# A change to a kernel

A Trainium2 kernel in raw Bass. Each change is traced through the code before it is run; then its result is given, and at the end why.

## The inputs

From the reference program:

~~~python
kernel_name = 'mk_adaln_d1_jaxref_r8_2db6c0'
_drawn_inputs = setup_inputs
def setup_inputs(seed: int=0):
    np.random.seed(seed)
    _w = jnp.asarray
    def _L0_attn_setup():
        import jax, jax.numpy as jnp
        import numpy as np
        BH = 32
        BW = 32
        key = jax.random.key(seed)
        k1, k2, k3, k4 = jax.random.split(key, 4)
        B, S, K, N = (2, 256, 512, 512)
        data = jax.random.normal(k1, (B, S, K), dtype=jnp.float32)
        weight = jax.random.normal(k2, (N, K), dtype=jnp.float32) * 0.02
        bias = jax.random.normal(k3, (N,), dtype=jnp.float32) * 0.02
        Nb, Kb = (N // BH, K // BW)
        block_on = jax.random.uniform(k4, (Nb, Kb)) < 0.3
        mask = jnp.repeat(jnp.repeat(block_on, BH, axis=0), BW, axis=1).astype(jnp.int32)
        return {'data': data, 'mask': mask, 'weight': weight, 'bias': bias}
    _L0_attn_in = _L0_attn_setup()
    def _L0_ffn_setup():
        import jax, jax.numpy as jnp
        import numpy as np
        DIM = 512
        HID = 1376
        R = 16
        SCALING = 32.0 / 16.0
        def _lora_linear(x, w, a, b):
            base = jnp.einsum('bsd,od->bso', x, w)
            low = jnp.einsum('bsr,or->bso', jnp.einsum('bsd,rd->bsr', x, a), b)
            return base + low * SCALING
        key = jax.random.key(seed)
        ks = jax.random.split(key, 10)
        s_in = 1.0 / np.sqrt(DIM)
        s_hid = 1.0 / np.sqrt(HID)
        return {'x': jax.random.normal(ks[0], (4, 256, DIM), jnp.float32), 'w1': jax.random.normal(ks[1], (HID, DIM), jnp.float32) * s_in, 'w3': jax.random.normal(ks[2], (HID, DIM), jnp.float32) * s_in, 'w2': jax.random.normal(ks[3], (DIM, HID), jnp.float32) * s_hid, 'lora_A1': jax.random.normal(ks[4], (R, DIM), jnp.float32) * s_in, 'lora_B1': jax.random.normal(ks[5], (HID, R), jnp.float32) * 0.02, 'lora_A3': jax.random.normal(ks[6], (R, DIM), jnp.float32) * s_in, 'lora_B3': jax.random.normal(ks[7], (HID, R), jnp.float32) * 0.02, 'lora_A2': jax.random.normal(ks[8], (R, HID), jnp.float32) * s_hid, 'lora_B2': jax.random.normal(ks[9], (DIM, R), jnp.float32) * 0.02}
    _L0_ffn_in = _L0_ffn_setup()
    _L0_c = _w((lambda *s: np.random.randn(*s).astype(np.float32) * 0.05)(2, 512))
    _L0_wmod = _w((lambda *s: np.random.randn(*s).astype(np.float32) * 0.05)(512, 6 * 512) * 512 ** (-0.5))
    _d = {'L0_attn_data': _L0_attn_in['data'], 'L0_attn_mask': _L0_attn_in['mask'], 'L0_attn_weight': _L0_attn_in['weight'], 'L0_attn_bias': _L0_attn_in['bias'], 'L0_ffn_w1': _L0_ffn_in['w1'], 'L0_ffn_w3': _L0_ffn_in['w3'], 'L0_ffn_w2': _L0_ffn_in['w2'], 'L0_ffn_lora_A1': _L0_ffn_in['lora_A1'], 'L0_ffn_lora_B1': _L0_ffn_in['lora_B1'], 'L0_ffn_lora_A3': _L0_ffn_in['lora_A3'], 'L0_ffn_lora_B3': _L0_ffn_in['lora_B3'], 'L0_ffn_lora_A2': _L0_ffn_in['lora_A2'], 'L0_ffn_lora_B2': _L0_ffn_in['lora_B2'], 'L0_c': _L0_c, 'L0_wmod': _L0_wmod}
    _x0 = _d['L0_attn_data']
    _d['L0_attn_data'] = jax.random.normal(jax.random.fold_in(jax.random.key(seed), 1), (2, 512, 512), dtype=_x0.dtype)
    del _x0
    return _d
def setup_inputs(seed=0):
    import zlib
    import numpy as np
    out = dict(_drawn_inputs(seed))
    spreads = {}
    factors = {'L0_attn_bias': 8.0}
    for name, (base, spread) in spreads.items():
        noise = np.random.default_rng([zlib.crc32(name.encode()), seed]).standard_normal(out[name].shape)
        drawn = base * np.exp(spread * noise) if base else spread * noise
        out[name] = jnp.asarray(drawn.astype(out[name].dtype))
    for name, factor in factors.items():
        out[name] = (out[name] * factor).astype(out[name].dtype)
    return out
~~~

## The kernel

This version passes the check below. Parts that the changes do not touch are left out, as marked.

~~~python
from contextlib import ExitStack
import numpy as np
import concourse.bass as bass
from concourse import mybir
P = 128
ALU = mybir.AluOpType
ACT = mybir.ActivationFunctionType
AX = mybir.AxisListType
F32 = mybir.dt.float32
F32R = mybir.dt.float32r
I32 = mybir.dt.int32
B, S, D, HID, R = 2, 512, 512, 1376, 16
# ... lines 13 to 16 left out
KT = D // P
T = S // P
TILES = B * T
NORMS = 2 * TILES
HT = -(-HID // P)
WIDTH = [min(P, HID - j * P) for j in range(HT)]
NB = D // BLOCK
HALF = D // 2
SLOTS = 4
# ... lines 26 to 28 left out
QUAD = 32
SHIFT_A, SCALE_A, GATE_A, SHIFT_F, SCALE_F, GATE_F = range(6)
# ... lines 31 to 36 left out
LORA_CUTS = [(LORA_B13, LORA_B13 + 2 * P), (LORA_A13, LORA_A2 + P), (LORA_B2, LORA_B13),
             (LORA_B13 + 2 * P, LORA_A13), (LORA_A2 + P, LORA_COLS)]
LORA_A = (1, 4)
# ... lines 40 to 46 stand in the diff
X1_POOL = (1, 3, 4, 5, 6, 7)
X2_POOL = (0, 1, 2, T, T + 2)
STEP_TURN = {3: 0, 4: 1, 5: 2, 6: 3}
# ... lines 50 to 56 stand in the diff
            jobs.append(("turn", STEP_TURN[s]))
    return jobs
SIDE_JOBS = side_jobs()
SIDE = {job: n for n, job in enumerate(SIDE_JOBS)}
def build(nc, x, mask, weight, bias, ffn, lora, c, wmod_a, wmod, identity, consts, out):
    x_rows = x.rearrange("(b p t) d -> b p t d", b=B, p=P)
    out_rows = out.rearrange("b (p t) d -> b p t d", p=P)
    wmod_rows = wmod.rearrange("(k p) n -> p k n", p=P)
    with ExitStack() as ctx:
        def sb(name, shape, dt=F32, at=ctx):
            return at.enter_context(nc.sbuf_tensor(name, shape, dt))
        def sem(name):
            return ctx.enter_context(nc.semaphore(name))
        xt = sb("xt", [P, B, T, D])
        ht_hi = [sb(f"ht_hi{b}", [P, KT, S], F32R) for b in range(B)]
        ht_lo = [sb(f"ht_lo{b}", [P, KT, S], F32R) for b in range(B)]
        work = sb("work", [P, T, D])
# ... lines 74 to 78 left out
        gates_f = sb("gates_f", [P, HALF])
        parts = sb("parts", [P, LORA_COLS], F32R)
        b13 = sb("b13", [P, 2, P], F32R)
        shift = sb("shift", [P, 2, KT, B])
        one_plus = sb("one_plus", [P, 2, KT, B])
        stats = sb("stats", [P, 2, 6])
# ... lines 85 to 91 stand in the diff
                up_hi.append(sb(f"w13_hi{j}", [P, KT, 2, WIDTH[j]], F32R, at))
                up_lo.append(sb(f"w13_lo{j}", [P, KT, 2, WIDTH[j]], F32R, at))
                down_hi.append(sb(f"w2_hi{j}", [P, D], F32R, at))
# ... lines 95 to 97 left out
        with ExitStack() as early:
            mask_sb = sb("mask_sb", [P, KT, D], I32, at=early)
            wa = sb("wa", [P, KT, D], at=early)
            mask_part = sb("mask_part", [P, KT * NB], at=early)
            block_on = sb("block_on", [P, KT * NB], at=early)
            ct = sb("ct", [P, KT, B], at=early)
            silu_c = sb("silu_c", [P, KT, 2, QUAD], at=early)
            bias_raw = sb("bias_raw", [QUAD + 1, D], at=early)
            mod_rows = sb("mod_rows", [P, HALF], at=early)
            gates_a = sb("gates_a", [P, HALF], at=early)
# ... lines 108 to 114 left out
            const = sb("const", [P, CONST_COLS], at=early)
            lora_raw = sb("lora_raw", [P, LORA_RAW], at=early)
            ident = sb("ident", [P, P], at=early)
        weight_tiles(range(EARLY_TILES, HT), ctx)
        mid = [wa[:, t] for t in range(T)]
        gate_row_a = [mask_sb[:, b].bitcast(F32) for b in range(B)]
        acc = [ctx.enter_context(nc.psum_tensor(f"acc{t}", [P, D], F32)) for t in range(T)]
        up_a = ctx.enter_context(nc.psum_tensor("up_a", [P, S], F32))
        up_b = ctx.enter_context(nc.psum_tensor("up_b", [P, S], F32))
        side = [ctx.enter_context(nc.psum_tensor(f"side{n}", [P, 512], F32)) for n in range(2)]
        c_loaded = sem("c_loaded")
        const_loaded = sem("const_loaded")
        ident_loaded = sem("ident_loaded")
        bias_loaded = sem("bias_loaded")
        x_loaded = [[sem(f"x_loaded{b}_{t}") for t in range(T)] for b in range(B)]
# ... lines 130 to 132 left out
        wmod_ga_loaded = sem("wmod_ga_loaded")
        wmod_f_loaded = sem("wmod_f_loaded")
        wmod_gf_loaded = sem("wmod_gf_loaded")
# ... lines 136 to 144 left out
        half_on_ready = sem("half_on_ready")
        parts_high_ready = sem("parts_high_ready")
        parts_ready = sem("parts_ready")
        mask_summed = sem("mask_summed")
        mask_out = sem("mask_out")
        block_on_ready = sem("block_on_ready")
# ... lines 151 to 154 left out
        col_a_ready = sem("col_a_ready")
        mod_out = sem("mod_out")
        mod_rows_ready = sem("mod_rows_ready")
        cols_out = sem("cols_out")
        cols_ready = sem("cols_ready")
        gate_out = sem("gate_out")
# ... lines 161 to 166 stand in the diff
        exponent_ready = sem("exponent_ready")
        variance_ready = sem("variance_ready")
        rstd_ready = sem("rstd_ready")
        centre_ready = sem("centre_ready")
        normed = sem("normed")
        normed_by_act = sem("normed_by_act")
        turned = sem("turned")
        h_ready = sem("h_ready")
# ... lines 175 to 178 left out
        attn_gated = sem("attn_gated")
        x1_by_pool = sem("x1_by_pool")
        x1_by_dve = sem("x1_by_dve")
        b13_ready = sem("b13_ready")
        merge_out = sem("merge_out")
        merged = sem("merged")
# ... lines 185 to 199 left out
        def weight_parts(r):
            j, n = divmod(r, 3)
            if n < 2:
                half = slice(n * KT // 2, (n + 1) * KT // 2)
                src = raw[:, r % SLOTS, 0:KT * WIDTH[j]].rearrange("p (k m n) -> p k m n", k=KT // 2, m=2)
                return src, up_hi[j][:, half], up_lo[j][:, half]
            return raw[0:WIDTH[j], r % SLOTS], down_hi[j][0:WIDTH[j]], down_lo[j][0:WIDTH[j]]
        def lora_place(n):
# ... lines 208 to 218 stand in the diff
        def x1_done(n):
            by_pool = sum(m in X1_POOL for m in range(n + 1))
            return (x1_by_pool, by_pool) if n in X1_POOL else (x1_by_dve, n + 1 - by_pool)
        def x2_done(n):
# ... lines 223 to 229 stand in the diff
                row = (2 * b + half) * QUAD
                queue.dma_start(dst[:, half * HALF:(half + 1) * HALF],
                                (gates_a, gates_f)[n][row:row + 1].unsqueeze(1).broadcast_to([1, P, HALF])
                                ).then_inc(gate_row_loaded[n][b], 16)
        block = ctx.enter_context(nc.Block())
        @block.sync
        def _(sp):
            def load_x(b):
                for t in range(T):
                    sp.dma_start(xt[:, b, t], x_rows[b, :, t]).then_inc(x_loaded[b][t], 16)
# ... lines 240 to 242 left out
            def load_lora(n):
                lo, hi = LORA_CUTS[n]
                if n == LORA_EARLY:
                    sp.wait_ge(parts_ready, LORA_EARLY)
                sp.dma_start(lora_place(n), lora[:, lo:hi]).then_inc(lora_loaded[n], 16)
            def load_mod(lo, hi, loaded):
                sp.dma_start(wmod_sb[:, :, (lo - GATE_A) * D:(hi - GATE_A) * D], wmod_rows[:, :, lo * D:hi * D]
                             ).then_inc(loaded, 16)
            load_x(0)
            for k in range(KT):
                sp.dma_start(wmod_a_sb[:, k], wmod_a[k]).then_inc(wmod_a_loaded[k], 16)
# ... lines 254 to 262 stand in the diff
                    load_lora(2)
                elif r == 4:
                    for n in range(LORA_EARLY, len(LORA_CUTS)):
# ... lines 266 to 269 left out
            for b in range(B):
                sp.wait_ge(*((down_gated, T) if b else (gates_ready, 2)))
                load_gates(sp, 1, b)
            for n in range(TILES):
                sp.wait_ge(*x2_done(n))
                sp.dma_start(out_rows[n // T, :, n % T], xt[:, n // T, n % T]).then_inc(stored, 16)
            sp.wait_ge(stored, 16 * TILES)
        @block.gpsimd
        def _(pool):
            nc.gpsimd.memset(silu_c[:], 0.0).then_inc(silu_c_cleared, 1)
# ... lines 280 to 282 left out
            def root(n, count):
# ... lines 284 to 288 left out
                nc.gpsimd.tensor_tensor(rstd[:, at], rstd[:, at], exponent[:, 0:count], ALU.pow
                                        ).then_inc(rstd_ready, count)
            def low(q):
                i, k = divmod(q, KT)
                b, _ = PASSES[i]
                pool.wait_ge(high_ready, q + 1)
                if q < CHUNKS:
                    pool.wait_ge(h_ready, q + 1)
                    src, tile = hbuf[:, q % 2], (slice(None), k)
                else:
                    src = work[:, k].rearrange("p (k s) -> p k s", k=KT)
                    tile = (slice(None), slice(None), slice(k * P, (k + 1) * P))
                nc.gpsimd.tensor_tensor(ht_lo[b][tile], src, f32(ht_hi[b][tile]), ALU.subtract
                                        ).then_inc(low_by_pool, 1)
            def spread(j):
                w = WIDTH[j]
                pool.wait_ge(parts_ready, 1 if j < 2 else len(LORA_CUTS))
                pool.wait_ge(half_on_ready, 1)
                if j:
                    pool.wait_ge(merge_out, 3 * (j - 1) + 2)
                for n in range(2):
                    nc.gpsimd.tensor_scalar(b13[:, n, 0:w],
                                            f32(parts[:, LORA_B13 + j * P:LORA_B13 + j * P + w]),
                                            half_on[:, n:n + 1], None, ALU.mult).then_inc(b13_ready, 1)
            def add_x1(n):
                b, t = divmod(n, T)
                pool.wait_ge(attn_gated, n + 1)
                nc.gpsimd.tensor_tensor(xt[:, b, t], mid[n % T], xt[:, b, t], ALU.add).then_inc(x1_by_pool, 1)
            def add_x2(n):
                b, t = divmod(n, T)
                pool.wait_ge(down_gated, n + 1)
                nc.gpsimd.tensor_tensor(xt[:, b, t], work[:, t], xt[:, b, t], ALU.add).then_inc(x2_by_pool, 1)
# ... lines 321 to 323 left out
            pool.wait_ge(rstd_ready, 2)
            pool.wait_ge(bias_high_ready, 2)
            nc.gpsimd.tensor_tensor(bias_parts[QUAD:QUAD + 1], bias_raw[QUAD:QUAD + 1],
# ... lines 327 to 353 stand in the diff
            spread(6)
            low(13)
            spread(7)
            low(14)
            spread(8)
            low(15)
            spread(9)
            spread(10)
# ... lines 362 to 365 left out
        def _(act):
            act.dma_start(ident[:], identity).then_inc(ident_loaded, 16)
            act.dma_start(ct[:], c).then_inc(c_loaded, 16)
            act.dma_start(const[:], consts).then_inc(const_loaded, 16)
            for row in range(2):
                act.dma_start(bias_raw[row * QUAD:row * QUAD + 1], bias[row:row + 1]).then_inc(bias_loaded, 16)
            act.wait_ge(c_loaded, 16)
            act.wait_ge(silu_c_cleared, 1)
            nc.scalar.activation(silu_c[:, :, 0, 0:B], ct[:], ACT.Silu).then_inc(silu_c_ready, 1)
            nc.scalar.activation(silu_c[:, :, 1, 0:1], ct[:, :, 1:2], ACT.Silu).then_inc(silu_c_ready, 1)
            act.wait_ge(bias_loaded, 32)
            act.wait_ge(bias_cleared, 1)
            for row in range(2):
                at = slice(row * QUAD, row * QUAD + 1)
# ... lines 380 to 391 stand in the diff
                return shift[:, second, k, b:b + 1], one_plus[:, second, k, b:b + 1]
            def high(q):
                i, k = divmod(q, KT)
                b, second = PASSES[i]
                act.wait_ge(turned, q + 1)
                if second:
                    act.wait_ge(cols_ready, 1)
                    act.wait_ge(attn_out, T * (b + 1))
                else:
                    act.wait_ge(col_a_ready, k + 1)
                bias_col, scale = columns_of(q)
                nc.scalar.activation(ht_hi[b][:, k], turn_bank(q)[:], ACT.Identity, bias=bias_col, scale=scale
                                     ).then_inc(high_ready, 1)
            def whole(q):
                act.wait_ge(high_ready, q + 1)
                if q >= 2:
                    act.wait_ge(*low_done(q - 2))
                bias_col, scale = columns_of(q)
                nc.scalar.activation(hbuf[:, q % 2], turn_bank(q)[:], ACT.Identity, bias=bias_col, scale=scale
                                     ).then_inc(h_ready, 1)
            def modulate_tile(t):
                b, second = PASSES[3]
                act.wait_ge(turned, CHUNKS + t + 1)
                act.wait_ge(cols_ready, 1)
                src = side[SIDE[("turn", t)] % 2]
                for k in range(KT):
                    last = nc.scalar.activation(
                        work[:, t, k * P:(k + 1) * P], src[:, k * P:(k + 1) * P], ACT.Identity,
                        bias=shift[:, second, k, b:b + 1], scale=one_plus[:, second, k, b:b + 1])
                last.then_inc(h_ready, 1)
                act.wait_ge(h_ready, CHUNKS + t + 1)
                act.wait_ge(attn_out, TILES)
                nc.scalar.activation(ht_hi[b][:, :, t * P:(t + 1) * P], work[:, t].rearrange("p (k s) -> p k s", k=KT),
                                     ACT.Copy).then_inc(high_ready, 1)
            def weight_high(r):
                act.wait_ge(merged, r + 1)
                src, dst, _ = weight_parts(r)
                nc.scalar.activation(dst, src, ACT.Copy).then_inc(w_high_ready, 1)
            def gate_abs(n):
                act.wait_ge(gate_out, n + 1)
                if n:
                    act.wait_ge(gates_ready, 1)
                nc.scalar.activation(g[:, 0:HALF], gate_bank(n)[:, 0:HALF], ACT.Abs, scale=2.0
                                     ).then_inc(gate_abs_ready, 1)
            def lora_high(n):
                lo, hi = LORA_CUTS[n]
                act.wait_ge(lora_loaded[n], 16)
                nc.scalar.activation(parts[:, lo:hi], lora_place(n), ACT.Copy).then_inc(parts_high_ready, 1)
# ... lines 440 to 445 stand in the diff
            high(1)
            masked_weight_high(1)
            whole(1)
            masked_weight_high(2)
            high(2)
# ... lines 451 to 478 stand in the diff
                more = s + 1 < HT
                act.wait_ge(h1_out, s + 1)
                if s:
                    act.wait_ge(g_low_ready, s)
                else:
                    act.wait_ge(gates_ready, 2)
                nc.scalar.activation(g[0:w], up_a[0:w], ACT.Silu).then_inc(silu_ready, 1)
                if s == 0:
                    for n in range(LORA_EARLY, len(LORA_CUTS)):
                        lora_high(n)
# ... lines 489 to 492 left out
                nc.scalar.activation(g_hi[s % 2][0:w], g[0:w], ACT.Copy).then_inc(g_high_ready, 1)
# ... lines 494 to 498 left out
        def _(dve):
            nc.vector.memset(f32(ht_lo[1][:, 0]), 1.0).then_inc(warm_ready, 1)
            def moment(n):
                i, t = divmod(n, T)
# ... lines 503 to 509 left out
                nc.vector.bn_stats(stats[:, n % 2], xt[:, b, t]).then_inc(stats_ready, 1)
                dve.wait_ge(stats_ready, n + 1)
                nc.vector.bn_aggr(moments[:, n], stats[:, n % 2]).then_inc(moments_ready, 1)
            def norm(n):
                i, t = divmod(n, T)
                b, _ = PASSES[i]
                dve.wait_ge(rstd_ready, n + 1)
                if i:
# ... lines 518 to 527 stand in the diff
                dve.wait_ge(high_ready, q + 1)
                dve.wait_ge(h_ready, q + 1)
                nc.vector.tensor_tensor(ht_lo[b][:, k], hbuf[:, q % 2], f32(ht_hi[b][:, k]), ALU.subtract
                                        ).then_inc(low_by_dve, 1)
            def columns_a(k):
                dve.wait_ge(col_a_out, k + 1)
                at = k * 2 * B
                nc.vector.tensor_copy(shift[:, 0, k], up_b[:, at:at + B])
                nc.vector.tensor_scalar(one_plus[:, 0, k], up_b[:, at + B:at + 2 * B], 1.0, None, ALU.add
# ... lines 537 to 543 stand in the diff
            def mask_sum(k):
                dve.wait_ge(mask_loaded[k], 16)
# ... lines 546 to 548 left out
            def mask_weight(k):
                blocks = slice(k * NB, (k + 1) * NB)
                dve.wait_ge(mask_out, k + 1)
                nc.vector.tensor_scalar(block_on[:, blocks], up_a[:, blocks], 0.0, None, ALU.is_gt
                                        ).then_inc(block_on_ready, 1)
                dve.wait_ge(block_on_ready, k + 1)
                dve.wait_ge(wa_loaded[k], 16)
                tile = wa[:, k].rearrange("p (n c) -> p n c", c=BLOCK)
                nc.vector.tensor_tensor(tile, tile, block_on[:, blocks].unsqueeze(2).broadcast_to([P, NB, BLOCK]),
                                        ALU.mult).then_inc(wa_masked, 1)
# ... lines 559 to 561 left out
            def gates_of(n):
                dst = (gates_a, gates_f)[n]
                dve.wait_ge(gate_abs_ready, n + 1)
                nc.vector.tensor_scalar(dst[:], gate_bank(n)[:, 0:HALF], 0.0, -0.5, ALU.is_ge, ALU.add
                                        ).then_inc(gate_sign_ready, 1)
                dve.wait_ge(gate_sign_ready, n + 1)
                nc.vector.scalar_tensor_tensor(dst[:], g[:, 0:HALF], 2 * GATE_MIN, dst[:], ALU.max, ALU.mult
                                               ).then_inc(gates_ready, 1)
            def lora_part(n):
                lo, hi = LORA_CUTS[n]
                keep = KEEP_A if n in LORA_A else KEEP_B
                dve.wait_ge(parts_high_ready, n + 1)
                nc.vector.scalar_tensor_tensor(parts[:, lo:hi], f32(parts[:, lo:hi]), const[:, keep:keep + 1],
                                               lora_place(n), ALU.mult, ALU.add).then_inc(parts_ready, 1)
# ... lines 576 to 582 stand in the diff
            def add_x1(n):
                b, t = divmod(n, T)
                dve.wait_ge(attn_gated, n + 1)
                nc.vector.tensor_tensor(xt[:, b, t], mid[n % T], xt[:, b, t], ALU.add).then_inc(x1_by_dve, 1)
            def merge(r):
                src, _, _ = weight_parts(r)
                rows = WIDTH[r // 3] if r % 3 == 2 else P
                cols = D if r % 3 == 2 else KT * WIDTH[r // 3]
                dve.wait_ge(raw_loaded[r % SLOTS], 16 * (r // SLOTS + 1))
                dve.wait_ge(merge_out, r + 1)
                w = raw[0:rows, r % SLOTS, 0:cols]
                nc.vector.scalar_tensor_tensor(w, merge_bank(r)[0:rows, 0:cols], SCALING, w,
                                               ALU.mult, ALU.add).then_inc(merged, 1)
            def weight_low(r):
                src, high, low_part = weight_parts(r)
                dve.wait_ge(w_high_ready, r + 1)
                nc.vector.tensor_tensor(low_part, src, f32(high), ALU.subtract).then_inc(w_ready, 1)
            def down_end(n):
                b, t = divmod(n, T)
                dve.wait_ge(down_out, n + 1)
                dve.wait_ge(gate_row_loaded[1][b], 32)
                if b:
                    dve.wait_ge(*x2_done(n - T))
                nc.vector.tensor_tensor(work[:, t], acc[t][:], gate_row[:], ALU.mult).then_inc(down_gated, 1)
                if n in X2_POOL:
# ... lines 608 to 613 stand in the diff
            moment(3)
# ... lines 615 to 622 stand in the diff
            masked_weight_low(0)
            columns_a(1)
            mask_weight(1)
            low(0)
# ... lines 627 to 632 left out
            columns_a(3)
            mask_weight(3)
# ... lines 635 to 665 stand in the diff
            for s in range(B * HT):
                w = WIDTH[s % HT]
# ... lines 668 to 670 left out
                if s == 1:
                    for n in range(LORA_EARLY, len(LORA_CUTS)):
                        lora_part(n)
                if more:
                    merge(3 * (s + 1))
                    merge(3 * (s + 1) + 1)
# ... lines 677 to 680 left out
                nc.vector.tensor_tensor(g[0:w], up_b[0:w], g[0:w], ALU.mult).then_inc(g_ready, 1)
# ... lines 682 to 689 left out
                if s in (1, 2):
                    n = 3 * T + 2 * (s - 1)
                    norm(n)
                    norm(n + 1)
# ... lines 694 to 698 left out
        @block.tensor
        def _(pe):
# ... lines 701 to 732 stand in the diff
            def mod_column(k):
                pe.wait_ge(wmod_a_loaded[k], 16)
                if k:
                    pe.wait_ge(col_a_ready, k)
                for v in range(2):
                    at = (2 * k + v) * B
                    for i in range(KT):
                        last = nc.tensor.matmul(up_b[:, at:at + B], wmod_a_sb[:, k, i, v], silu_c[:, i, 0, 0:B],
                                                start=(i == 0), stop=(i == KT - 1))
# ... lines 742 to 766 stand in the diff
                if k:
                    pe.wait_ge(block_on_ready, k)
                nc.tensor.matmul(up_a[:, blocks], const[:, BLOCK_ONES:BLOCK_ONES + P], mask_part[:, blocks],
# ... lines 770 to 775 left out
            def attend(b, k, m):
                if m == 0:
                    pe.wait_ge(high_ready, KT * b + k + 1)
                    if b == 0:
                        pe.wait_ge(wa_high_ready, k + 1)
                elif m == 1:
                    if b == 0:
                        pe.wait_ge(wa_ready, k + 1)
                else:
                    pe.wait_ge(*low_done(KT * b + k))
                h, w = ((ht_hi, wa_hi), (ht_hi, wa_lo), (ht_lo, wa_hi))[m]
                for t in range(T):
                    nc.tensor.matmul(acc[t][:], h[b][:, k, t * P:(t + 1) * P], w[k][:], start=False, stop=False)
            def attend_last(b):
                k = KT - 1
                pe.wait_ge(high_ready, KT * (b + 1))
                if b == 0:
                    pe.wait_ge(wa_ready, KT)
                pe.wait_ge(*low_done(KT * b + k))
                for t in range(T):
                    tile = slice(t * P, (t + 1) * P)
                    nc.tensor.matmul(acc[t][:], ht_hi[b][:, k, tile], wa_hi[k][:], start=False, stop=False)
                    nc.tensor.matmul(acc[t][:], ht_hi[b][:, k, tile], wa_lo[k][:], start=False, stop=False)
                    nc.tensor.matmul(acc[t][:], ht_lo[b][:, k, tile], wa_hi[k][:], start=False, stop=True
                                     ).then_inc(attn_out, 1)
            def merge(r):
# ... lines 802 to 810 stand in the diff
                if n < 2:
                    pe.wait_ge(b13_ready, 2 * (j + 1))
                    for k in range(KT // 2):
                        at = LORA_A13 + (n * KT // 2 + k) * P
                        last = nc.tensor.matmul(dst[:, k * 2 * w:(k + 1) * 2 * w], parts[:, at:at + P],
                                                b13[:, :, 0:w], start=True, stop=True)
                else:
                    at, b2 = LORA_A2 + (j // 2) * P, LORA_B2 + j % 2 * D
                    last = nc.tensor.matmul(dst[0:w], parts[:, at:at + w], parts[:, b2:b2 + D], start=True, stop=True)
                last.then_inc(merge_out, 1)
            def up(s, n, dst, signal):
                b, j = divmod(s, HT)
                w = WIDTH[j]
                pe.wait_ge(w_high_ready, 3 * j + 2)
                for m, (w_part, h) in enumerate([(up_hi, ht_hi), (up_lo, ht_hi), (up_hi, ht_lo)]):
                    if m == 1:
                        pe.wait_ge(w_ready, 3 * j + 2)
                    for k in range(KT):
# ... lines 829 to 832 left out
                        last = nc.tensor.matmul(dst[0:w], w_part[j][:, k, n], h[b][:, k],
                                                start=(m == 0 and k == 0), stop=(m == 2 and k == KT - 1))
                last.then_inc(signal, 1)
            def down(s, t):
# ... lines 837 to 845 left out
                last = nc.tensor.matmul(acc[t][:], lo, down_hi[j][0:w], start=False, stop=(j == HT - 1))
                if j == HT - 1:
                    last.then_inc(down_out, 1)
# ... lines 849 to 853 left out
            pe.wait_ge(const_loaded, 16)
# ... lines 855 to 859 left out
            turn(0)
            turn(1)
            mod_column(1)
            mask_blocks(1)
            attend(0, 0, 0)
            attend(0, 0, 1)
            mod_column(2)
            mask_blocks(2)
            attend(0, 0, 2)
            turn(2)
            attend(0, 1, 0)
            attend(0, 1, 1)
            mod_column(3)
# ... lines 873 to 908 stand in the diff
                more = s + 1 < HT
                if s == HT:
                    pe.wait_ge(high_ready, CHUNKS + T)
                    pe.wait_ge(low_by_pool, CHUNKS + T - len(LOW_DVE))
                pe.wait_ge(*((silu_ready, s) if s else (h_ready, CHUNKS - 1)))
                up(s, 0, up_a, h1_out)
                if more and s != 1:
                    merge(3 * (s + 1))
                    merge(3 * (s + 1) + 1)
                pe.wait_ge(*((g_ready, s) if s else (h_ready, CHUNKS)))
                up(s, 1, up_b, h3_out)
                if s == 1:
                    pe.wait_ge(parts_ready, len(LORA_CUTS))
                    merge(3 * (s + 1))
                    merge(3 * (s + 1) + 1)
# ... lines 924 to 932 left out
def launch_inputs(x, mask, weight, bias, w1, w3, w2, a1, b1, a3, b3, a2, b2, c, wmod):
# ... lines 934 to 943 left out
    for n, (a, b) in enumerate(((a1, b1), (a3, b3))):
        rows = slice(n * RANKS, (n + 1) * RANKS)
# ... lines 946 to 949 left out
        at = LORA_A2 + (j // 2) * P
        lora[(j % 2) * RANKS:(j % 2 + 1) * RANKS, at:at + w] = stack(a2[:, j * P:j * P + w])
    p = np.arange(P)
    consts = np.zeros((P, CONST_COLS), np.float32)
    consts[:, BLOCK_ONES:BLOCK_ONES + P] = p[:, None] // BLOCK == p // BLOCK
    consts[:, KEEP_B] = -(p // (2 * R) % 2)
# ... lines 956 to 961 stand in the diff
        "weight": by_feature(weight.T),
        "bias": np.tile(bias, (2, 1)),
# ... lines 964 to 969 left out
        "consts": consts,
# ... lines 971 to 988 left out
~~~

## The check

Each version is built for the chip and then run in the instruction-level simulator with its race detector on. The run must end, and the outputs must be finite and agree with the reference within bounds. A version can fail by a data race, a semaphore race, a deadlock, NaN or inf, wrong values, a read of memory that it has not written, or a refusal by the build. The simulator fills memory that was never written with NaN and refuses most reads of bytes that still belong to an earlier tile. The race detector takes semaphore waits and drains, with what follows from them, as order. Queue order serves between TensorE's matmuls and transposes, except in the row-tile case below; on another engine it does not order a compute instruction's write after an earlier compute instruction's read, whatever the distance. It also counts as data races, when nothing orders them, two engines on one PSUM bank and 32-partition quadrant, reads included; two matmuls from different row tiles of one tiling mode into one bank and quadrant; and two Pool instructions in which different Q7 cores both read or both write the same 16 partitions, the cores being counted from each operand's start partition. A wait on an engine's compute instruction covers its earlier compute instructions. Most reads of SBUF or PSUM bytes last written under another tensor's name are refused, padding included.

## Change 1, to the kernel above

~~~diff
--- before.py
+++ after.py
@@ -40,7 +40,8 @@
 LORA_RAW = sum(hi - lo for lo, hi in LORA_CUTS[0:LORA_EARLY])
 BLOCK_ONES, KEEP_B, KEEP_A = 0, P, P + 1
 HALF_ON = P + 2
-CONST_COLS = P + 4
+SELECT = P + 4
+CONST_COLS = P + 6
 PASSES = [(0, 0), (1, 0), (0, 1), (1, 1)]
 CHUNKS = 12
 LOW_DVE = (0, 8, 9, 10, 11)
@@ -50,7 +51,7 @@
 MERGES = [("merge", r) for r in range(3 * HT)]
 FIRST_MERGES = 2
 def side_jobs():
-    jobs = [("gate", 1), MERGES[2]]
+    jobs = [MERGES[2]]
     for s in range(HT):
         jobs += MERGES[3 * (s + 1):3 * (s + 2)]
         if s in STEP_TURN:
@@ -85,7 +86,7 @@
         moments = sb("moments", [P, NORMS, 2])
         rstd = sb("rstd", [P, NORMS])
         exponent = sb("exponent", [P, T])
-        centre = sb("centre", [P, T])
+        centre = sb("centre", [P, 2 * T])
         half_on = sb("half_on", [P, 2])
         def weight_tiles(js, at):
             for j in js:
@@ -161,6 +162,8 @@
         gate_abs_ready = sem("gate_abs_ready")
         gate_sign_ready = sem("gate_sign_ready")
         gates_ready = sem("gates_ready")
+        gate_spread = sem("gate_spread")
+        gate_copied = sem("gate_copied")
         gate_row_loaded = [[sem(f"gate_row_loaded{n}_{b}") for b in range(B)] for n in range(2)]
         stats_ready = sem("stats_ready")
         moments_ready = sem("moments_ready")
@@ -208,11 +211,9 @@
             start = sum(hi - lo for lo, hi in LORA_CUTS[n // LORA_EARLY * LORA_EARLY:n])
             return lora_raw[:, start:start + LORA_CUTS[n][1] - LORA_CUTS[n][0]]
         def turn_bank(q):
-            return side[q % 2] if q < 2 * KT else (up_a, up_b)[q % 2]
+            return (up_a, up_b)[q % 2] if 2 * KT <= q < 2 * KT + 2 else side[q % 2]
         def merge_bank(r):
             return (up_a, up_b)[r] if r < FIRST_MERGES else side[SIDE[("merge", r)] % 2]
-        def norm_done(i, t):
-            return (normed_by_act, t + 1) if i == 1 else (normed, T * (i - (i > 1)) + t + 1)
         def low_done(q):
             by_dve = sum(n in LOW_DVE for n in range(q + 1))
             return (low_by_dve, by_dve) if q in LOW_DVE else (low_by_pool, q + 1 - by_dve)
@@ -223,7 +224,7 @@
             by_pool = sum(m in X2_POOL for m in range(n + 1))
             return (x2_by_pool, by_pool) if n in X2_POOL else (x2_by_dve, n + 1 - by_pool)
         def gate_bank(n):
-            return side[SIDE[("gate", 1)] % 2] if n else up_b
+            return (up_b, up_a)[n]
         def load_gates(queue, n, b):
             dst = gate_row if n else gate_row_a[b]
             for half in range(2):
@@ -254,9 +255,9 @@
                 load_attention(k)
             load_mod(GATE_A, SHIFT_F, wmod_ga_loaded)
             load_x(1)
-            load_mod(SHIFT_F, GATE_F, wmod_f_loaded)
             load_lora(0)
             load_lora(1)
+            load_mod(SHIFT_F, GATE_F, wmod_f_loaded)
             for r in range(3 * HT):
                 if r == 2:
                     load_mod(GATE_F, GATE_F + 1, wmod_gf_loaded)
@@ -327,27 +328,28 @@
                                     f32(bias_parts[QUAD:QUAD + 1]), ALU.subtract).then_inc(bias_ready, 1)
             pool.wait_ge(bias_ready, 1)
             root(2, 2)
-            for q in range(1, KT):
-                low(q)
+            low(1)
+            low(2)
             root(T, 2)
+            low(3)
             root(T + 2, 2)
+            spread(0)
+            add_x1(1)
+            add_x1(3)
             low(KT)
             low(KT + 1)
-            add_x1(1)
-            add_x1(3)
-            low(KT + 2)
             root(2 * T, 2)
             root(2 * T + 2, 2)
+            low(KT + 2)
             low(KT + 3)
-            spread(0)
+            spread(1)
             for n in range(T, TILES):
                 if n in X1_POOL:
                     add_x1(n)
-            spread(1)
             spread(2)
+            spread(3)
             root(3 * T, 2)
             root(3 * T + 2, 2)
-            spread(3)
             spread(4)
             spread(5)
             low(12)
@@ -380,12 +382,14 @@
                 nc.scalar.activation(bias_parts[at], bias_raw[at], ACT.Copy).then_inc(bias_high_ready, 1)
             def mod_evacuate():
                 act.wait_ge(mod_out, 1)
-                nc.scalar.activation(mod_rows[:], up_b[:, 0:HALF], ACT.Copy).then_inc(mod_rows_ready, 1)
-            def norm(t):
-                act.wait_ge(centre_ready, 1)
-                act.wait_ge(turned, KT)
-                nc.scalar.activation(work[:, t], xt[:, 1, t], ACT.Identity, bias=centre[:, t:t + 1],
-                                     scale=rstd[:, T + t:T + t + 1]).then_inc(normed_by_act, 1)
+                nc.scalar.activation(mod_rows[:], up_a[:, 0:HALF], ACT.Copy).then_inc(mod_rows_ready, 1)
+            def norm(n):
+                i, t = divmod(n, T)
+                act.wait_ge(centre_ready, n - 1)
+                if i:
+                    act.wait_ge(turned, KT)
+                nc.scalar.activation(work[:, t], xt[:, i, t], ACT.Identity, bias=centre[:, n:n + 1],
+                                     scale=rstd[:, n:n + 1]).then_inc(normed_by_act, 1)
             def columns_of(q):
                 i, k = divmod(q, KT)
                 b, second = PASSES[i]
@@ -440,6 +444,8 @@
             def masked_weight_high(k):
                 act.wait_ge(wa_masked, k + 1)
                 nc.scalar.activation(wa_hi[k][:], wa[:, k], ACT.Copy).then_inc(wa_high_ready, 1)
+            norm(2)
+            norm(3)
             high(0)
             masked_weight_high(0)
             whole(0)
@@ -451,28 +457,38 @@
             whole(2)
             masked_weight_high(3)
             high(3)
+            gate_abs(0)
             whole(3)
-            gate_abs(0)
-            for b in range(B):
-                act.wait_ge(gates_ready, 1)
-                load_gates(act, 0, b)
             lora_high(0)
             lora_high(1)
-            for t in range(T):
-                norm(t)
-            for q in range(KT, 2 * KT):
-                high(q)
-                whole(q)
-                if q == KT + 1:
-                    mod_evacuate()
-                elif q == KT + 2:
-                    lora_high(2)
+            norm(T)
+            norm(T + 1)
+            act.wait_ge(gate_spread, 1)
+            nc.scalar.activation(gate_row_a[0], up_b[:], ACT.Copy).then_inc(gate_copied, 1)
+            norm(T + 2)
+            norm(T + 3)
+            load_gates(act, 0, 1)
+            high(4)
+            whole(4)
+            high(5)
+            mod_evacuate()
+            whole(5)
+            high(6)
+            whole(6)
+            high(7)
+            whole(7)
             weight_high(0)
             weight_high(1)
             gate_abs(1)
-            for q in range(2 * KT, 3 * KT):
-                high(q)
-                whole(q)
+            high(8)
+            high(9)
+            whole(8)
+            high(10)
+            high(11)
+            whole(9)
+            whole(10)
+            whole(11)
+            lora_high(2)
             weight_high(2)
             for s in range(B * HT):
                 w = WIDTH[s % HT]
@@ -518,10 +534,11 @@
                     dve.wait_ge(turned, KT * i)
                 nc.vector.tensor_scalar(work[:, t], xt[:, b, t], moments[:, n, 0:1], rstd[:, n:n + 1],
                                         ALU.subtract, ALU.mult).then_inc(normed, 1)
-            def centres():
-                dve.wait_ge(rstd_ready, 2 * T)
-                nc.vector.scalar_tensor_tensor(centre[:], moments[:, T:2 * T, 0], -1.0, rstd[:, T:2 * T],
-                                               ALU.mult, ALU.mult).then_inc(centre_ready, 1)
+            def centres(n):
+                dve.wait_ge(rstd_ready, n + 2)
+                at = slice(n, n + 2)
+                nc.vector.scalar_tensor_tensor(centre[:, at], moments[:, at, 0], -1.0, rstd[:, at],
+                                               ALU.mult, ALU.mult).then_inc(centre_ready, 2)
             def low(q):
                 i, k = divmod(q, KT)
                 b, _ = PASSES[i]
@@ -537,7 +554,7 @@
                                         ).then_inc(col_a_ready, 1)
             def columns_f():
                 dve.wait_ge(cols_out, 1)
-                src = up_b[:, 0:HALF].rearrange("p (c v h b) -> p v h c b", c=2, v=2, h=2)
+                src = up_a[:, 0:HALF].rearrange("p (c v h b) -> p v h c b", c=2, v=2, h=2)
                 nc.vector.tensor_copy(shift[:, 1].rearrange("p (h c) b -> p h c b", h=2), src[:, 0, :, :, 0:B])
                 nc.vector.tensor_scalar(one_plus[:, 1].rearrange("p (h c) b -> p h c b", h=2), src[:, 1, :, :, 0:B],
                                         1.0, None, ALU.add).then_inc(cols_ready, 1)
@@ -576,7 +593,10 @@
             def attn_gate(n):
                 b, t = divmod(n, T)
                 dve.wait_ge(attn_out, n + 1)
-                dve.wait_ge(gate_row_loaded[0][b], 32)
+                if b:
+                    dve.wait_ge(gate_row_loaded[0][b], 32)
+                else:
+                    dve.wait_ge(gate_copied, 1)
                 if b:
                     dve.wait_ge(*x1_done(n - T))
                 nc.vector.tensor_tensor(mid[n % T], acc[t][:], gate_row_a[b], ALU.mult).then_inc(attn_gated, 1)
@@ -608,6 +628,8 @@
                     return
                 dve.wait_ge(down_gated, n + 1)
                 nc.vector.tensor_tensor(xt[:, b, t], work[:, t], xt[:, b, t], ALU.add).then_inc(x2_by_dve, 1)
+            dve.wait_ge(const_loaded, 16)
+            nc.vector.tensor_copy(half_on[:], const[:, HALF_ON:HALF_ON + 2]).then_inc(half_on_ready, 1)
             moment(0)
             moment(1)
             moment(2)
@@ -615,8 +637,7 @@
             norm(0)
             norm(1)
             mask_sum(0)
-            norm(2)
-            norm(3)
+            centres(2)
             columns_a(0)
             mask_weight(0)
             mask_sum(1)
@@ -635,31 +656,32 @@
             moment(4)
             moment(5)
             masked_weight_low(3)
+            centres(4)
             gates_of(0)
             moment(6)
             moment(7)
-            dve.wait_ge(const_loaded, 16)
-            nc.vector.tensor_copy(half_on[:], const[:, HALF_ON:HALF_ON + 2]).then_inc(half_on_ready, 1)
-            centres()
+            centres(6)
             lora_part(0)
             lora_part(1)
-            for n in range(T):
-                attn_gate(n)
+            attn_gate(1)
+            attn_gate(3)
+            attn_gate(0)
             add_x1(0)
+            attn_gate(2)
             add_x1(2)
+            merge(0)
+            merge(1)
             for n in range(2 * T, 3 * T):
                 moment(n)
             columns_f()
-            for n in range(2 * T, 3 * T):
-                norm(n)
-            lora_part(2)
-            merge(0)
-            merge(1)
             weight_low(0)
             weight_low(1)
             gates_of(1)
+            for n in range(2 * T, 3 * T):
+                norm(n)
             for q in range(2 * KT, 3 * KT):
                 low(q)
+            lora_part(2)
             merge(2)
             for n in range(T, 2 * T):
                 attn_gate(n)
@@ -701,32 +723,32 @@
             def free_side(job):
                 n = SIDE[job]
                 if n < 2:
-                    pe.wait_ge(h_ready, 2 * KT - 1 + n)
+                    pe.wait_ge(h_ready, CHUNKS - 1 + n)
                 else:
                     kind, index = SIDE_JOBS[n - 2]
-                    if kind == "gate":
-                        pe.wait_ge(gates_ready, index + 1)
-                    elif kind == "turn":
+                    if kind == "turn":
                         pe.wait_ge(h_ready, CHUNKS + index + 1)
                     else:
                         pe.wait_ge(merged, index + 1)
                 return side[n % 2]
             def turn(q):
                 i, k = divmod(q, KT)
-                pe.wait_ge(*norm_done(i, T - 1))
+                pe.wait_ge(normed_by_act, min(2 + T * i, 2 + T))
+                if i != 1:
+                    pe.wait_ge(normed, 2 + T * (i - 1) if i else 2)
                 if q == 2 * KT:
                     pe.wait_ge(merged, 1)
                 elif q == 2 * KT + 1:
                     pe.wait_ge(merged, FIRST_MERGES)
                 elif q >= 2:
-                    pe.wait_ge(h_ready, q - 1)
+                    pe.wait_ge(h_ready, q - 1 if q < 2 * KT else q - 3)
                 dst = turn_bank(q)
                 for t in range(T):
                     last = nc.tensor.transpose(dst[:, t * P:(t + 1) * P], work[:, t, k * P:(k + 1) * P], ident[:])
                 last.then_inc(turned, 1)
             def turn_tile(t):
                 dst = free_side(("turn", t))
-                pe.wait_ge(*norm_done(3, t))
+                pe.wait_ge(normed, 2 + T + t + 1)
                 for k in range(KT):
                     last = nc.tensor.transpose(dst[:, k * P:(k + 1) * P], work[:, t, k * P:(k + 1) * P], ident[:])
                 last.then_inc(turned, 1)
@@ -742,25 +764,39 @@
                 last.then_inc(col_a_out, 1)
             def mod_rows_f():
                 pe.wait_ge(wmod_f_loaded, 16)
+                pe.wait_ge(block_on_ready, KT)
                 for k in range(KT):
                     for q in range(4):
                         at = ((SHIFT_F, SCALE_F)[q // 2] - GATE_A) * D + q % 2 * HALF
-                        last = nc.tensor.matmul(up_b[q * QUAD:(q + 1) * QUAD, 0:HALF], silu_c[:, k, 0],
+                        last = nc.tensor.matmul(up_a[q * QUAD:(q + 1) * QUAD, 0:HALF], silu_c[:, k, 0],
                                                 wmod_sb[:, k, at:at + HALF], start=(k == 0), stop=(k == KT - 1))
                 last.then_inc(mod_out, 1)
             def columns_f():
                 pe.wait_ge(mod_rows_ready, 1)
                 for c in range(2):
-                    last = nc.tensor.transpose(up_b[:, c * P:(c + 1) * P], mod_rows[:, c * P:(c + 1) * P], ident[:])
+                    last = nc.tensor.transpose(up_a[:, c * P:(c + 1) * P], mod_rows[:, c * P:(c + 1) * P], ident[:])
                 last.then_inc(cols_out, 1)
-            def gate_rows(n, dst):
+            def gate_rows(n):
                 vector = GATE_F if n else GATE_A
+                if n:
+                    pe.wait_ge(wmod_gf_loaded, 16)
+                    pe.wait_ge(cols_ready, 1)
+                else:
+                    pe.wait_ge(wmod_ga_loaded, 16)
+                    pe.wait_ge(col_a_ready, KT)
                 for k in range(KT):
                     for q in range(4):
                         at = (vector - GATE_A) * D + q % 2 * HALF
-                        last = nc.tensor.matmul(dst[q * QUAD:(q + 1) * QUAD, 0:HALF], silu_c[:, k, q // 2],
+                        last = nc.tensor.matmul(gate_bank(n)[q * QUAD:(q + 1) * QUAD, 0:HALF], silu_c[:, k, q // 2],
                                                 wmod_sb[:, k, at:at + HALF], start=(k == 0), stop=(k == KT - 1))
                 last.then_inc(gate_out, 1)
+            def spread_gate():
+                pe.wait_ge(gates_ready, 1)
+                for half in range(2):
+                    last = nc.tensor.matmul(up_b[:, half * HALF:(half + 1) * HALF],
+                                            const[:, SELECT + half:SELECT + half + 1].broadcast_to([P, P]),
+                                            gates_a[:], start=True, stop=True)
+                last.then_inc(gate_spread, 1)
             def mask_blocks(k):
                 blocks = slice(k * NB, (k + 1) * NB)
                 pe.wait_ge(mask_summed, k + 1)
@@ -802,9 +838,9 @@
                 j, n = divmod(r, 3)
                 w = WIDTH[j]
                 if r == 0:
-                    pe.wait_ge(block_on_ready, KT)
+                    pe.wait_ge(gates_ready, 2)
                 elif r == 1:
-                    pe.wait_ge(cols_ready, 1)
+                    pe.wait_ge(gate_copied, 1)
                 else:
                     free_side(("merge", r))
                 dst = merge_bank(r)
@@ -873,36 +909,33 @@
             mask_blocks(3)
             attend(0, 1, 2)
             turn(3)
-            pe.wait_ge(col_a_ready, KT)
-            pe.wait_ge(wmod_ga_loaded, 16)
-            gate_rows(0, up_b)
+            gate_rows(0)
             for m in range(3):
                 attend(0, 2, m)
             attend_last(0)
+            spread_gate()
+            mod_rows_f()
             turn(4)
             turn(5)
-            pe.wait_ge(gates_ready, 1)
-            mod_rows_f()
             attend_bias(1)
             for m in range(3):
                 attend(1, 0, m)
+            columns_f()
             turn(6)
-            columns_f()
             for m in range(3):
                 attend(1, 1, m)
+            gate_rows(1)
             turn(7)
-            pe.wait_ge(parts_ready, 2)
-            merge(0)
             for m in range(3):
                 attend(1, 2, m)
+            pe.wait_ge(parts_ready, 2)
             merge(1)
-            attend_last(1)
-            pe.wait_ge(wmod_gf_loaded, 16)
-            gate_rows(1, free_side(("gate", 1)))
+            merge(0)
             turn(8)
             turn(9)
             turn(10)
             turn(11)
+            attend_last(1)
             pe.wait_ge(parts_ready, LORA_EARLY)
             merge(2)
             for s in range(B * HT):
@@ -956,6 +989,7 @@
     consts[:, KEEP_A] = -(p // R % 2)
     for n in range(2):
         consts[:, HALF_ON + n] = p // RANKS == n
+        consts[n * QUAD, SELECT + n] = 1.0
     return {
         "x": x.reshape(B * S, D),
         "mask": by_feature(mask.T),
~~~

### Trace

1. Hunks in order.
- Constants: `SELECT = P + 4`, `CONST_COLS = P + 6`.
- `side_jobs` loses `("gate", 1)`, so `MERGES[2]` is job 0.
- `centre` grows to `[P, 2 * T]`, 16 bytes more per partition.
- New semaphores `gate_spread` and `gate_copied`.
- `turn_bank`: q = 8, 9 use up_a, up_b; every other q uses side[q % 2]. `norm_done` is gone. `gate_bank` becomes (up_b, up_a).
- SP: `load_mod(SHIFT_F, GATE_F, ...)` moves behind lora 0 and 1.
- Pool: new order of low, root, spread, add_x1.
- ACT: `mod_evacuate` reads up_a. `norm(n)` covers n = 2..7. The copy of up_b to `gate_row_a[0]` is new. The rest is reordered.
- DVE: `centres(n)` handles pairs, `columns_f` reads up_a, `attn_gate` waits `gate_copied` for b = 0, gates run 1, 3, 0, 2, and merge(0), merge(1) move ahead of `columns_f`.
- PE: new waits in `free_side`, `turn`, `gate_rows` and `merge`; new `spread_gate`; merge(1) is issued before merge(0); attend_last(1) comes after turn(11).
- Host: two selector entries.

2. Selector: are its bytes and operands sound? `consts[n * QUAD, SELECT + n] = 1.0` sets rows 0 and 32 in columns P+4 and P+5, inside CONST_COLS. `const` arrives by one DMA, and PE has `pe.wait_ge(const_loaded, 16)`. The rhs `gates_a[:]` is written on all 128 partitions by `gates_of(0)`, since the four 32-row matmuls fill up_b. The stationary operand is a stride-0 read in SBUF, the output is 256 fp32 in one bank, and each matmul starts and stops alone. The second start clears bits only, not the first half's data. Rows 0 and 32 are the two halves for batch 0, matching `row = (2 * b + half) * QUAD`.

3. Does `spread_gate` overwrite up_b too soon? `pe.wait_ge(gates_ready, 1)` follows `gates_of(0)`, whose sign step had waited on `gate_abs_ready`. Both readers of up_b are therefore done.

4. Can the ACT copy into mask_sb meet a reader? It waits `gate_spread`, and that follows `gates_ready` 1. DVE issues `gates_of(0)` after its mask_sum calls, and a wait covers earlier instructions of that engine. The lines inside `mask_sum` are partly left out, but the mask reduction feeds `mask_out` and then `block_on_ready`. No conflict is visible.

5. Norm counts. `centres(2)` takes centre_ready to 2, `centres(4)` to 4, `centres(6)` to 6. ACT norm(2) needs 1, norm(3) needs 2, norm(4) needs 3, norm(7) needs 6. turn(0) needs normed_by_act 2 and normed 2. turn(4) needs 6 by ACT. turn(8) needs normed 6, which is 2 + 4. turn_tile(0) needs 7. All are consistent.

6. Does the early part reach the attention gates? `centres(4)` needs rstd_ready 6, from Pool root(4) after low(2), which needs whole(2). ACT whole(2) needs DVE low(0), issued earlier. `centres(6)` needs root(6) after low(3), which needs whole(3) after `gate_abs(0)`. That needs PE `gate_rows(0)`, gated by col_a_ready 4 and wmod_ga_loaded. lora_high(0), lora_high(1) then feed lora_part(0), lora_part(1), and spread(0) follows. PE attend_last(0) needs low 3 and wa_ready. No cycle appears, so DVE arrives at `attn_gate(1)`.

7. Gates out of index order: do the attn_gated thresholds still name the right writer? Each gate increments by one.
- attn_gate(1): value 1, writes mid[1].
- attn_gate(3): value 2, writes mid[3].
- attn_gate(0): value 3, writes mid[0].
- Then `add_x1(0)`: `dve.wait_ge(attn_gated, n + 1)` waits for 1, which attn_gate(1) supplied.
- attn_gate(2): value 4, writes mid[2].
- Then `add_x1(2)` waits for 3, which attn_gate(0) supplied.
Pool add_x1(1) waits 2 and add_x1(3) waits 4; these cover their writers.

8. Is anything else between `attn_gate(0)` and `add_x1(0)`? The gate is `tensor_tensor(mid[n % T], ...)`, and the very next DVE instruction reads `mid[n % T]` for the same n = 0. Its only wait is satisfied by `attn_gate(1)`, two instructions before `attn_gate(0)`. The Trainium skill's VectorE page says that the per-op DRAIN does not make a same-engine read-after-write safe, and that the tail of the previous write is seen stale without a semaphore. In the old order, value 1 came from gate 0 itself. Thus mid[0] is an unordered write and read, and mid[2] repeats it. This holds on every schedule.

9. Next, merge order. DVE now runs `merge(0)` before `columns_f()`. It waits `merge_out` 1, which only PE merges give. PE reaches `merge(1)` after `gate_rows(1)`, which has `pe.wait_ge(cols_ready, 1)`. `cols_ready` is incremented only in DVE `columns_f`, behind that merge. PE waits on DVE and DVE waits on PE: a cycle.

10. A second cycle lies behind it. PE merge(0) waits `gates_ready` 2, given by `gates_of(1)`, which DVE issues after `merge(1)`. That merge waits merge_out 2, while PE merge(1) supplies only 1. The swapped order would also let DVE merge(0) read up_a once merge(1) alone had finished in up_b, a third defect of counting.

11. Remaining places. `free_side` for n < 2 waits h_ready 11 or 12, the last readers of side 0 and side 1, which is right for turn(10) and turn(11). turn(10) waits h_ready 7 for side 0 and turn(11) waits 8 for side 1, covering q = 6 and q = 7. `mod_rows_f` on up_a waits `block_on_ready` KT, so the mask reads are over. Its evacuation and transposes are chained by mod_out and mod_rows_ready.

12. Weighing. Two certain faults stand. The DVE read of mid[0] after `attn_gate(0)` comes first in the stream. The cols_ready and merge_out cycle is reached a few instructions later. If the race detector reports at the access, the forecast is a data race on mid[0]; a detector that reports only after a finished run would show the deadlock instead. The earlier fault is ranked first.

Verdict before the run: it fails with a data race (chance of passing: 2 in 100).

### Result

The version failed with a data race.

~~~text
RaceCondition: Single-core race (core 0)
READ(wa) without proper synchronization with prior op WRITE(wa) which is DVE instruction #55, but this READ is only synchronized with DVE instructions through #53.
Prior Instruction I-781 : DVE TensorTensor wait:S[gate_copied]>=1 out=[dt.float32@wa_set:[[2048, 128], [1, 512]]] in=[dt.float32@acc0_set:[[512, 128], [1, 512]], dt.float32@mask_sb_set:[[2048, 128], [1, 512]]] op=AluOpType.mult  update:S[attn_gated]++1
Current Instruction I-783 : DVE TensorTensor wait:S[attn_gated]>=1 out=[dt.float32@xt_set:[[4096, 128], [1, 512]]] in=[dt.float32@wa_set:[[2048, 128], [1, 512]], dt.float32@xt_set:[[4096, 128], [1, 512]]] op=AluOpType.add  update:S[x1_by_dve]++1
~~~

## Trying a fix

Step 8 found it: I-781, `attn_gate(0)`, writes `mid[0]`, the message's `wa`, as DVE #55. I-783, `add_x1(0)`, waits `attn_gated` 1, covering only #53. Each add needs its gate's place in order 1, 3, 0, 2. The cycles of steps 9 and 10 need reordering too.

~~~diff
--- before.py
+++ after.py
@@ -218,4 +218,6 @@
             by_dve = sum(n in LOW_DVE for n in range(q + 1))
             return (low_by_dve, by_dve) if q in LOW_DVE else (low_by_pool, q + 1 - by_dve)
+        def attn_gate_done(n):
+            return attn_gated, (3, 1, 4, 2)[n] if n < T else n + 1
         def x1_done(n):
             by_pool = sum(m in X1_POOL for m in range(n + 1))
@@ -314,5 +316,5 @@
             def add_x1(n):
                 b, t = divmod(n, T)
-                pool.wait_ge(attn_gated, n + 1)
+                pool.wait_ge(*attn_gate_done(n))
                 nc.gpsimd.tensor_tensor(xt[:, b, t], mid[n % T], xt[:, b, t], ALU.add).then_inc(x1_by_pool, 1)
             def add_x2(n):
@@ -478,7 +480,7 @@
             high(7)
             whole(7)
+            gate_abs(1)
             weight_high(0)
             weight_high(1)
-            gate_abs(1)
             high(8)
             high(9)
@@ -603,5 +605,5 @@
             def add_x1(n):
                 b, t = divmod(n, T)
-                dve.wait_ge(attn_gated, n + 1)
+                dve.wait_ge(*attn_gate_done(n))
                 nc.vector.tensor_tensor(xt[:, b, t], mid[n % T], xt[:, b, t], ALU.add).then_inc(x1_by_dve, 1)
             def merge(r):
@@ -670,12 +672,12 @@
             attn_gate(2)
             add_x1(2)
-            merge(0)
-            merge(1)
             for n in range(2 * T, 3 * T):
                 moment(n)
             columns_f()
+            gates_of(1)
+            merge(0)
+            merge(1)
             weight_low(0)
             weight_low(1)
-            gates_of(1)
             for n in range(2 * T, 3 * T):
                 norm(n)
@@ -918,4 +920,5 @@
             turn(4)
             turn(5)
+            pe.wait_ge(attn_gated, T)
             attend_bias(1)
             for m in range(3):
@@ -930,6 +933,6 @@
                 attend(1, 2, m)
             pe.wait_ge(parts_ready, 2)
+            merge(0)
             merge(1)
-            merge(0)
             turn(8)
             turn(9)
~~~

The adds now wait 3, 1, 4 and 2, which name their own gates. `columns_f`, `gate_abs(1)` and `gates_of(1)` precede both merges, and the moments precede them for Pool's roots, so the cycles open. The PE wait for four gates guards `acc` before `attend_bias(1)` whatever its left-out lines wait for. The remaining risk is a left-out count or buffer reuse that depends on the old order; a pass is likely. Chance of passing: 80 in 100.

The patched version passed the check.

The pass, in the simulator and not on a chip, bears out the patch as a whole: it cures the race, and neither cycle is left in the printed order. No hunk was tested alone. `pe.wait_ge(attn_gated, T)` is a precaution about the left-out lines of `attend_bias` and may be more order than needed. Given up are `merge(1)` ahead of `merge(0)` on PE and the DVE merges ahead of the moments and `columns_f()`.

## Why change 1 failed

The deciding rule is the check's own: semaphore waits and drains, with what follows from them, count as order, and among compute instructions queue order serves only between TensorE's matmuls and transposes, except in the row-tile case. Before the change, `for n in range(T)` made value n + 1 come from gate n, which protected both DVE adds.

The order of the merges has its own rule: a wait must not stand in front of the instruction on which its increment depends. Step 10 named `gates_of(1)` behind the DVE merges. ACT closed a like cycle: `weight_high(1)` waits `merged` 2 in front of `gate_abs(1)`, which `gates_of(1)` needs. DVE `merge(1)` gives that count after `merge_out` 2, for which PE `merge(0)` must run, and PE `merge(0)` needs `gates_of(1)`. With PE `merge(0)` issued first, as in the patch, `weight_high(0)` in front of `gate_abs(1)` would close the cycle as well.

Chip harm is unclear. The Trainium skill's VectorE page says that DRAIN does not make such a read safe. However, it measured a scalar operand and a read of the written tail, whereas this add starts at the tile's head.

The trace in hindsight. The forecast was right. Steps 7 and 8 decided it, and both hold. Step 4 rested partly on left-out lines of `mask_sum`.

The result settles which fault is reported first. The cycles of steps 9 and 10 were never run to a deadlock, but the printed code holds them. The patched version puts `columns_f()` and `gates_of(1)` before the DVE merges and `gate_abs(1)` before `weight_high(0)`. PE issues `merge(0)` first, still into up_a, so the miscount of `merge_out` is gone too.

The trace did not ask whether the merges could stay in front of the moments. Likely they could not: Pool `root(2 * T, 2)`, whose left-out lines likely wait for those moments, precedes `low(KT + 2)`, which PE needs before it reaches a merge.

To carry over. When calls that increment one counting semaphore are reordered, recompute which call supplies each value, and check every `n + 1` wait, same-engine readers included, against the write it must cover.
